# A change to a kernel

A Trainium2 kernel in Tile. Each change is traced through the code before it is run; then its result is given, and at the end why.

## The inputs

From the reference program:

~~~python
kernel_name = 'mk_gnn_preln_d1_gnn_r8_c1a144'
def setup_inputs(seed: int=0):
    np.random.seed(seed)
    _w = jnp.asarray
    def _rec_inputs():
        import jax
        import jax.numpy as jnp
        _gk = jax.random.key(seed)
        x = -0.0005121 + 1.001 * jax.random.normal(jax.random.fold_in(_gk, 1), (12500, 64), jnp.float32)
        _s = jax.random.randint(jax.random.fold_in(_gk, 2), (200000,), 0, 12500, jnp.int32)
        _d = jax.random.randint(jax.random.fold_in(_gk, 3), (200000,), 0, 12500, jnp.int32)
        _loop = jnp.arange(12500, dtype=jnp.int32)
        src = jnp.concatenate([_s, _d, _loop])
        dst = jnp.concatenate([_d, _s, _loop])
        _o = jnp.argsort(dst, stable=True)
        src = src[_o]
        dst = dst[_o]
        edge_attr_32 = -9.77346e-05 + 0.999888 * jax.random.normal(jax.random.fold_in(_gk, 12), (412500, 32), jnp.float32)
        return (x, src, dst, edge_attr_32)
    x, src, dst, edge_attr_32 = _rec_inputs()
    def _L0_gnn_setup():
        import jax, jax.numpy as jnp
        import numpy as np
        N_NODES = 6250
        N_EDGES = 200000
        NODE_DIM = 64
        EDGE_DIM = 32
        UNITS = 64
        def _glorot(key, shape):
            fan_in, fan_out = (shape[0], shape[1])
            lim = jnp.sqrt(6.0 / (fan_in + fan_out))
            return jax.random.uniform(key, shape, jnp.float32, -lim, lim)
        key = jax.random.key(seed)
        ks = jax.random.split(key, 16)
        msg_in = 2 * NODE_DIM + EDGE_DIM
        upd_in = NODE_DIM + UNITS
        return {'node_features': jax.random.normal(ks[0], (N_NODES, NODE_DIM), jnp.float32), 'edge_features': jax.random.normal(ks[1], (N_EDGES, EDGE_DIM), jnp.float32), 'senders': jax.random.randint(ks[2], (N_EDGES,), 0, N_NODES, jnp.int32), 'receivers': jnp.sort(jax.random.randint(ks[3], (N_EDGES,), 0, N_NODES, jnp.int32)), 'W1': _glorot(ks[4], (msg_in, UNITS)), 'b1': jnp.zeros((UNITS,), jnp.float32), 'W2': _glorot(ks[5], (UNITS, UNITS)), 'b2': jnp.zeros((UNITS,), jnp.float32), 'Wa1': _glorot(ks[6], (msg_in, UNITS)), 'ba1': jnp.zeros((UNITS,), jnp.float32), 'Wa2': _glorot(ks[7], (UNITS, 1)), 'ba2': jnp.zeros((1,), jnp.float32), 'Wu1': _glorot(ks[8], (upd_in, UNITS)), 'bu1': jnp.zeros((UNITS,), jnp.float32), 'Wu2': _glorot(ks[9], (UNITS, UNITS)), 'bu2': jnp.zeros((UNITS,), jnp.float32)}
    _L0_gnn_all = _L0_gnn_setup()
    _L0_gnn_in = {k: v for k, v in _L0_gnn_all.items() if k in ('W1', 'b1', 'W2', 'b2', 'Wa1', 'ba1', 'Wa2', 'ba2', 'Wu1', 'bu1', 'Wu2', 'bu2')}
    del _L0_gnn_all
    return {'x': x, 'src': src, 'dst': dst, 'edge_attr_32': edge_attr_32, 'L0_gnn_W1': _L0_gnn_in['W1'], 'L0_gnn_b1': _L0_gnn_in['b1'], 'L0_gnn_W2': _L0_gnn_in['W2'], 'L0_gnn_b2': _L0_gnn_in['b2'], 'L0_gnn_Wa1': _L0_gnn_in['Wa1'], 'L0_gnn_ba1': _L0_gnn_in['ba1'], 'L0_gnn_Wa2': _L0_gnn_in['Wa2'], 'L0_gnn_ba2': _L0_gnn_in['ba2'], 'L0_gnn_Wu1': _L0_gnn_in['Wu1'], 'L0_gnn_bu1': _L0_gnn_in['bu1'], 'L0_gnn_Wu2': _L0_gnn_in['Wu2'], 'L0_gnn_bu2': _L0_gnn_in['bu2']}
~~~

## The kernel

This version passes the check below. Parts that the changes do not touch are left out, as marked.

~~~python
from contextlib import ExitStack
import concourse.bass as bass
import concourse.tile as tile
from concourse import bass_isa, mybir
from concourse._compat import with_exitstack
from concourse.masks import make_identity
F32 = mybir.dt.float32
I32 = mybir.dt.int32
AF = mybir.ActivationFunctionType
ALU = mybir.AluOpType
AX = mybir.AxisListType
ENG = mybir.EngineType
PSUM = bass.MemoryType.PSUM
DRAM = bass.MemoryType.DRAM
P = 128
EP = 128
D = 64
DE = 32
U = 64
C = 2 * U
S1 = U + 1
K = 8
G = 16
R = 32
SHIFT = 8
W = R + SHIFT
WR = 64
H = K // 2
E2 = H * EP
B = 4
ACTS = 6
WINS = 3
NQ = 4
NC = 8
TABLES = 4
RAW = 4
STEP = 24
WARM = 3
ROUND = 12582912.0
WIDE = 128
EPS = 1e-5
NEG = -3.0e38
BIG = 3.0e38
PARTS = [("pair", 4 * C), ("we", C), ("bias", C), ("wu2h", 2 * D), ("wa2", U), ("bu2", D), ("w2b", U), ("wu1a", U), ("wu2", D), ("ba2", 1), ("w_bup", 2 * U), ("bu1", 1)]
HALVED = 3
WHY = "a receiver's number; windows past the last node are padded"
@with_exitstack
def gnn_kernel(ctx: ExitStack, tc: tile.TileContext, n_edges, x, src, dst, dst_row, first, edge,
               weights, out):
    nc = tc.nc
    NB = x.shape[0] // P
    T = src.shape[1]
    NG = T // K
    NP = NB * P
    CB = 14 if NB % 14 == 0 else 2
    full = n_edges // EP
    const = ctx.enter_context(tc.tile_pool(name="const", bufs=1))
    dram = ctx.enter_context(tc.tile_pool(name="dram", bufs=1, space=DRAM))
    ts_d = dram.tile([NP, C], F32, name="ts_d")
    tr_d = dram.tile([NP + WR, C], F32, name="tr_d")
    bu_d = dram.tile([U, NB, P], F32, name="bu_d")
    NT = -(-NB // NC)
    bq_d = dram.tile([NT, P, P // 2 * NC], F32, name="bq_d")
    xb_d = dram.tile([NT, P, NC * D], F32, name="xb_d")
    ident = const.tile([P, P], F32, name="ident")
    make_identity(nc, ident)
    w_all = const.tile([P, sum(n for _, n in PARTS)], F32, name="w_all")
    part, at = {}, 0
# ... lines 69 to 78 left out
    src_full = const.tile([P, T], I32, name="src_sb")
    src_sb = src_full[:EP]
    base_sb = const.tile([1, NG + 1], I32, name="base_sb")
    iota_w = const.tile([P, 2, W], F32, name="iota_w")
    nc.gpsimd.iota(iota_w, pattern=[[-SHIFT, 2], [1, W]], base=0, channel_multiplier=0,
                   allow_small_or_imprecise_dtypes=True)
    iota_p = const.tile([P, 1], F32, name="iota_p")
# ... lines 86 to 88 left out
    real = const.tile([EP, K], F32, name="real")
# ... lines 90 to 92 left out
    unreal = const.tile([EP, K], F32, name="unreal")
    nc.vector.tensor_scalar(unreal, real, 1.0, BIG, op0=ALU.subtract, op1=ALU.mult)
    zero = const.tile([P, P], F32, name="zero")
    nc.vector.memset(zero, 0.0)
    ones = const.tile([P, P], F32, name="ones")
    nc.vector.memset(ones, 1.0)
    starts = list(range(0, NG - 11, B)) + [NG - 11, NG - 9] + list(range(NG - 7, NG))
    NS = len(starts)
    nmax = const.tile([P, NS + 1], F32, name="nmax")
    nc.vector.memset(nmax[:, 0:1], BIG)
    total = const.tile([P, 1], F32, name="total")
    nc.vector.memset(total, 0.0)
    start = const.tile([P, 2], F32, name="start")
    nc.vector.memset(start[:, 0:1], 0.0)
    nc.vector.memset(start[:, 1:2], BIG)
    bases = const.tile([33, NG + 1], I32, name="bases")
    nc.vector.memset(bases[0:1, NG:], 0)
    nc.vector.memset(bases[32:33, NG:], 0)
    acts = [const.tile([EP, K, S1], F32, name=f"acts{i}") for i in range(ACTS)]
    for a in acts:
        nc.vector.memset(a[:, :, U:S1], 1.0)
    wins = [const.tile([P, 2, 2, C], F32, name=f"wins{i}") for i in range(WINS)]
    for w in wins:
        nc.vector.memset(w, 0.0)
    stack = const.tile([2 * D, C], F32, name="stack")
    w2t = const.tile([U, S1], F32, name="w2t")
    w2u = const.tile([S1, 2, U], F32, name="w2u")
    dloc = const.tile([EP, T], F32, name="dloc")
    bj = const.tile([P, NG, 2], F32, name="bj")
    hT = const.tile([2 * D, NB // 2, P], F32, name="hT")
    far = const.tile([EP, 3], F32, name="far")
    wrong = const.tile([EP, 1], I32, name="wrong")
    gather = ctx.enter_context(tc.tile_pool(name="gather", bufs=6))
    with tc.tile_pool(name="node1", bufs=1) as node1, \
            tc.tile_pool(name="node", bufs=2) as node, \
            tc.tile_pool(name="node_ps", bufs=2, space=PSUM) as node_ps:
        x_v = x.rearrange("(p b) d -> p b d", b=NB)
        nc.sync.dma_start(src_full[:, :RAW * K], src[:, :RAW * K])
        raws = [gather.tile([P, K, C], F32, name="gs").rearrange("p k c -> p (k c)").rearrange(
# ... lines 132 to 140 left out
        for c, n in chunks:
            xc = node.tile([P, CB, D], F32, name="xc", bufs=min(len(chunks), 8))[:, :n, :]
# ... lines 143 to 149 left out
        dst_full = node1.tile([P, T], I32, name="dst_sb")
        nc.sync.dma_start(dst_full, dst)
        dst_sb = dst_full[:EP]
        base_full = node1.tile([P, NG], I32, name="base_p")
# ... lines 154 to 156 left out
        pin = tc.keep_in_program_order
        def windows():
# ... lines 159 to 166 left out
            pin(nc.vector.tensor_scalar(bases[32:33, :NG], base_sb[:, :NG], float(W - NP // 2), 0.0,
                                        op0=ALU.add, op1=ALU.max))
            for h in range(2):
                pin(nc.vector.tensor_scalar(bj[:, :, h], base_full, iota_p, float(SHIFT * h),
                                            op0=ALU.add, op1=ALU.add))
            fall = node1.tile([EP, NG - 1], F32, name="fall")
            pin(nc.vector.tensor_tensor(fall, base_p[:, :NG - 1], base_p[:, 1:], ALU.subtract))
            pin(nc.vector.tensor_reduce(far[:, 2:3], fall, AX.X, ALU.max))
        eps = node1.tile([P, 1], F32, name="eps")
        nc.vector.memset(eps, EPS)
        pin(nc.scalar.activation(node1.tile([P, 1], F32, name="spare"), eps, AF.Sqrt))
        xms, sqs, rstds, hs, tss = ({} for _ in range(5))
        def squares(i):
            subtract(i)
            square(i)
        def subtract(i):
            n = chunks[i][1]
            total = node.tile([P, CB], F32, name="total")[:, :n]
            pin(nc.vector.tensor_reduce(total, xcs[i], AX.X, ALU.add))
            xm = xms[i] = xcs[i]
            pin(nc.vector.scalar_tensor_tensor(xm, total[:, :, None].to_broadcast([P, n, D]), -1.0 / D,
                                               xcs[i], op0=ALU.mult, op1=ALU.add))
        def square(i):
            n = chunks[i][1]
            sq = sqs[i] = node.tile([P, CB, D], F32, name="sq", bufs=3)[:, :n, :]
            pin(nc.scalar.activation(sq, xms[i], AF.Square))
        def totals(i):
            n = chunks[i][1]
            rstd = rstds[i] = node.tile([P, CB], F32, name="rstd")[:, :n]
            pin(nc.vector.tensor_reduce(rstd, sqs.pop(i), AX.X, ALU.add))
        def deviation(i):
            pin(nc.scalar.activation(rstds[i], rstds[i], AF.Sqrt, bias=eps, scale=1.0 / D))
        def normal(i):
            n = chunks[i][1]
            rstd = rstds.pop(i)
            pin(nc.vector.reciprocal(rstd, rstd))
            h = hs[i] = node.tile([P, CB, D], F32, name="h")[:, :n, :]
            pin(nc.vector.scalar_tensor_tensor(h, xms.pop(i), 0.0,
                                               rstd[:, :, None].to_broadcast([P, n, D]),
                                               op0=ALU.max, op1=ALU.mult))
        def transpose(i):
            c, nn = chunks[i]
            h = hs.pop(i)
            pts = []
            for b in range(0, nn, 8):
                n = min(8, nn - b)
                pt = node_ps.tile([P, 4, P], F32, name="pt")
                for k in range(n // 2):
                    pin(nc.tensor.transpose(pt[:, k, :], h[:, b + 2 * k:b + 2 * k + 2, :], ident))
                q = (c + b) // 2
                pin(nc.scalar.copy(hT[:, q:q + n // 2, :], pt[:, :n // 2, :]))
        def rows_of(pn, r, c, m):
            for k in range(m // 2):
                for h in range(2):
                    rows = slice(h * D, (h + 1) * D)
                    pin(nc.tensor.matmul(pn[:, h, k, :], hT[rows, c // 2 + k, :],
                                         w_pair[rows, r, h * C:(h + 1) * C], start=True, stop=True))
        def senders(i, first, last):
            c, nn = chunks[i]
            last = min(last, nn)
            if first == 0:
                tss[i] = node.tile([P, CB, C], F32, name="ts")[:, :nn, :]
            ts = tss[i]
            for b in range(first, last, 8):
                m = min(8, last - b)
                pn = node_ps.tile([P, 2, 4, C], F32, name="pn", bufs=3)
                rows_of(pn, 0, c + b, m)
                pin(nc.scalar.copy(ts[:, b:b + m, :].rearrange("p (k h) c -> p h k c", h=2), pn[:, :, :m // 2, :]))
            if last == nn:
                pin(nc.sync.dma_start(
                    ts_d.rearrange("(p b) f -> p b f", b=NB)[:, c:c + nn, :], tss.pop(i)))
        def products():
            w2t_ps = node_ps.tile([P, 4, P], F32, name="pt")[:U, 0, :S1]
            pin(nc.tensor.transpose(w2t_ps, w2b, ident[:S1, :S1]))
            pin(nc.scalar.copy(w2t, w2t_ps))
            w2u_ps = node_ps.tile([P, 4, P], F32, name="pt")[:S1, 0, :U]
            pin(nc.tensor.matmul(w2u_ps, w2t, wu1a, start=True, stop=True))
            pin(nc.scalar.copy(w2u, w2u_ps[:, None, :].to_broadcast([S1, 2, U])))
            for w in wins:
                for r in range(2):
                    rows = slice(WR + r * DE, WR + (r + 1) * DE)
                    pin(nc.scalar.copy(w[rows, :, r, :], we[rows, None, :].to_broadcast([DE, 2, C])))
        RD = 2 * K
        raw_sum, raw_dev = ([node1.tile([P, RD], F32, name=f"{k}{a}") for a in range(RAW // 2)]
# ... lines 251 to 253 left out
        def raw_center(a):
            pin(nc.vector.tensor_reduce(raw_sum[a], flats[a], AX.X, ALU.add))
            pin(nc.vector.scalar_tensor_tensor(flats[a], raw_sum[a][:, :, None].to_broadcast([P, RD, D]), -1.0 / D,
                                               flats[a], op0=ALU.mult, op1=ALU.add))
            sq = raw_sq[a] = node_ps.tile([P, 2, 4, C], F32, name="pn", bufs=3).rearrange(
                "p h k c -> p (h k c)").rearrange("p (r d) -> p r d", d=D)
            pin(nc.scalar.activation(sq, flats[a], AF.Square))
        def raw_total(a):
            pin(nc.vector.tensor_reduce(raw_dev[a], raw_sq.pop(a), AX.X, ALU.add))
            pin(nc.scalar.activation(raw_dev[a], raw_dev[a], AF.Sqrt, bias=eps, scale=1.0 / D))
        def raw_normal(a):
            pin(nc.vector.reciprocal(raw_dev[a], raw_dev[a]))
            pin(nc.vector.scalar_tensor_tensor(flats[a], flats[a], 0.0, raw_dev[a][:, :, None].to_broadcast([P, RD, D]),
                                               op0=ALU.max, op1=ALU.mult))
        def raw_turn(a):
            for r in range(2):
                pt = node_ps.tile([P, 4, P], F32, name="pt")
                for k in range(4):
                    pin(nc.tensor.transpose(pt[:, k, :], raws[a][:, r, 2 * k:2 * k + 2, :], ident))
                pin(nc.scalar.copy(raws[a][:, r, :, :], pt))
# ... lines 274 to 278 left out
        for i in range(nch + 1):
# ... lines 280 to 285 left out
            if i < nch:
                deviation(i)
            if i >= 2 and chunks[i - 2][1] > 8:
                senders(i - 2, 8, CB)
            if i + 2 < nch:
# ... lines 291 to 304 left out
        for c, nn in chunks:
            if c in raw_work:
                raw_work[c]()
            tr = node.tile([P, CB, C], F32, name="tr")[:, :nn, :]
            for b in range(0, nn, 8):
                n = min(8, nn - b)
                pn = node_ps.tile([P, 2, 4, C], F32, name="pn", bufs=3)
# ... lines 312 to 323 left out
def tile_bias(tc, c, first, v, work, ps, bus):
    nc = tc.nc
    pin = tc.keep_in_program_order
    m = min(NC, v["NB"] - c)
    if first:
        bus[c] = work.tile([U, P * NC], F32, name="bu", bufs=1)[:, :P * m]
    elif m <= 4:
        return
    i = 0 if first else 4
    n = min(4, m - i)
    pb = ps.tile([P, 4, P], F32, name="mt")[:, :n // 2, :]
    pin(nc.tensor.matmul(pb, v["w_bup"], v["hT"][:, (c + i) // 2:(c + i + n) // 2, :], start=True, stop=True))
    to = bus[c].rearrange("u (h p b) -> u h p b", h=2, b=m)
    for b in range(i, i + n):
        r = b % 2
        if b >= i + 2 and m // 2 > 1:
            continue
        q = 2 if m // 2 > 1 else 1
        rows = slice(r * U, (r + 1) * U)
        pin(nc.vector.tensor_scalar(
            to[:, :, :, b:b + 2 * q - 1:2],
            pb[rows, (b - i) // 2:(b - i) // 2 + q, :].rearrange("u q (h p) -> u h p q", h=2),
            v["bu1"][rows], None, op0=ALU.add))
def tile_bias_out(tc, c, v, bus):
    m = min(NC, v["NB"] - c)
    for h in range(2):
        tc.nc.sync.dma_start(v["bq_d"][c // NC, h * U:(h + 1) * U, :P // 2 * m],
                             bus[c][:, h * P // 2 * m:(h + 1) * P // 2 * m])
def halves(ap, c, n, h, NB):
    return ap.rearrange("(h p b) d -> h p b d", h=2, b=NB)[h, :, c:c + n, :].rearrange("p (k i) d -> p k (i d)", k=2)
def tile_rest(tc, c, step, v, work, rest):
    nc = tc.nc
    n = min(NC, v["NB"] - c)
    if step == 0:
        xt = rest[c] = work.tile([P, 4 * P], F32, name="xt", bufs=1)[:, :n * D]
        for h in range(2):
            nc.sync.dma_start(xt[:, h * n // 2 * D:(h + 1) * n // 2 * D], halves(v["x"], c, n, h, v["NB"]))
    elif step == 1:
        xv = rest[c].rearrange("p (b d) -> p b d", d=D)
        tc.keep_in_program_order(
            nc.vector.tensor_tensor(xv, xv, v["bu2_r"][:, None, :].to_broadcast([P, n, D]), ALU.add))
    else:
        nc.sync.dma_start(v["xb_d"][c // NC, :, :n * D], rest.pop(c))
def one_pass(tc, n_edges, v):
    nc = tc.nc
    NB, T, NG, NP, NT = (v[k] for k in ("NB", "T", "NG", "NP", "NT"))
# ... lines 370 to 376 left out
    AHEAD = 2
    starts, NS, nmax, total, start, ones, bases, acts, wins, stack, w2u = (
        v[k] for k in ("starts", "NS", "nmax", "total", "start", "ones", "bases", "acts", "wins",
                       "stack", "w2u"))
    batch = [sum(1 for i in starts if i <= g) - 1 for g in range(NG)]
    size = [e - i for i, e in zip(starts, starts[1:] + [NG])]
    pin = tc.keep_in_program_order
    with ExitStack() as ctx:
        keep = ctx.enter_context(tc.tile_pool(name="keep", bufs=1))
        NH = NP // 2
        sums = keep.tile([P, NH + 2 * W], F32, name="sums")
        stand = keep.tile([P, NH + 2 * W], F32, name="stand")
        base_lo, base_hi = bases[0:1], bases[32:33]
        scale = keep.tile([P, NS], F32, name="scale")
        inv = keep.tile([P, 1], F32, name="inv")
        eos = [keep.tile([P, NQ * H * P], F32, name=f"eo{i}") for i in range(2)]
        dbs = keep.tile([P, NQ * H * P], F32, name="dbs")
        hT = v["hT"].rearrange("d b p -> d (b p)")
        with tc.tile_pool(name="work2", bufs=2) as work2, \
                tc.tile_pool(name="small", bufs=3) as small, \
                tc.tile_pool(name="pre_ps", bufs=AHEAD + 1, space=PSUM) as pre_ps, \
                tc.tile_pool(name="one_ps", bufs=1, space=PSUM) as one_ps:
            pes, gss, lgs, ps_, psums, sps, pps, ees, mts, sms = ({} for _ in range(10))
            at_sp, at_lo, at_hi, bus, rest = {}, {}, {}, {}, {}
            tr_w = bass.AP(tensor=tr_d.tensor, offset=tr_d.offset,
                           ap=[[C, NP + WR - SHIFT], [SHIFT * C, 2], [1, C]])
            def registers(g, engine, at, base=base_sb, top=NP - 1):
                n = min(NQ, NG + (base is not base_sb) - g)
                _, regs = nc.values_load_multi_w_load_instructions(
                    base[0:1, g:g + n], engines=[engine], min_val=0, max_val=top,
                    skip_runtime_bounds_check_because=WHY)
                for i in range(n):
                    at[g + i] = regs[i]
            def load(g):
                t = g * K
                if g % NQ == 0:
                    registers(g, ENG.SP, at_sp)
                full = None if g < RAW else gather.tile([P, K, C], F32, name="gs")
                gss[g] = full
                for j in range(0 if g < RAW else K):
                    rows = WIDE if j == 3 else EP
                    nc.gpsimd.indirect_dma_start(
                        out=full[:rows, j, :], out_offset=None, in_=ts_d[:, :],
                        in_offset=bass.IndirectOffsetOnAxis(ap=src_full[:rows, t + j:t + j + 1], axis=0))
                if g % NQ == 0:
                    n = min(NQ, NG - g) * E2
                    eo = eos[g // NQ % 2]
                    i = g // NQ % 2
                    db = dbs[i * WR:(i + 1) * WR].bitcast(I32)
                    for i in range(g, min(g + NQ, NG)):
                        e = slice((i - g) * E2, (i - g + 1) * E2)
                        ees[i] = eo[:, e], db[:, e]
                    nc.sync.dma_start(eo[WR:, :n],
                                      edge[:, g * E2:g * E2 + n])
                    for r in range(2):
                        nc.sync.dma_start(
                            db[r * R:(r + 1) * R, :n],
                            bass.AP(tensor=dst_row.tensor, offset=dst_row[r:r + 1, g * E2:].offset,
                                    ap=[[0, R], [1, n]]))
                eo, db = ees.pop(g)
                win = wins[g % WINS]
                for r in range(2):
                    nc.sync.dma_start(win[r * R:(r + 1) * R, :, r, :],
                                      tr_w[bass.ds(at_sp[g], R), :, :])
                for h in range(2):
                    e = slice(h * E2 // 2, (h + 1) * E2 // 2)
                    pin(nc.vector.tensor_scalar(eo[:WR, e], db[:, e], bj[g // NQ % 2 * WR:(g // NQ % 2 + 1) * WR, g, h:h + 1], None,
                                                op0=ALU.is_equal))
                pe = pes[g] = pre_ps.tile([P, K, C], F32, name="pe")[:EP]
                for q in range(H):
                    pin(nc.tensor.matmul(pe[:, 2 * q:2 * q + 2, :], eo[:, q * EP:(q + 1) * EP],
                                         win[:, q // 2, :, :], start=True,
                                         stop=g >= RAW))
                    if g < RAW:
                        turned = v["raws"][g // 2][:, g % 2].rearrange("p k d -> p (k d)")
                        pin(nc.tensor.matmul(pe[:, 2 * q:2 * q + 2, :], turned[:, q * EP:(q + 1) * EP],
                                             v["w_pair"][:, 0], start=False, stop=True))
            def begin(g):
                gs = gss.pop(g)
                sm = sms[g] = work2.tile([EP, K, C], F32, name="sm", bufs=2)
                if g < RAW:
                    pin(nc.vector.tensor_copy(sm, pes[g]))
                else:
                    pin(nc.vector.tensor_tensor(sm, pes[g], gs, ALU.add))
                pin(nc.scalar.activation(pes[g], sm, AF.Tanh))
            def end(g, then=None):
                s = batch[g]
                if g == starts[s]:
                    lgs[s] = small.tile([EP, B * K], F32, name="lg")
                gs, th = sms.pop(g), pes.pop(g)
                def message():
                    pin(nc.vector.scalar_tensor_tensor(acts[g % ACTS][:, :, 0:U], th[:, :, U:C], 1.0,
                                                       gs[:, :, U:C], op0=ALU.add, op1=ALU.mult))
                if g < NG - 1:
                    message()
                att = th[:, :, 0:U]
                pin(nc.vector.scalar_tensor_tensor(att, th[:, :, 0:U], 1.0, gs[:, :, 0:U],
                                                   op0=ALU.add, op1=ALU.mult))
                pin(nc.vector.tensor_tensor(att, att, wa2[:EP, None, :].to_broadcast([EP, K, U]),
                                            ALU.mult))
                k = (g - starts[s]) * K
                pin(nc.vector.tensor_reduce(lgs[s][:, k:k + K], att, AX.X, ALU.add))
                if then:
                    then()
                if g == starts[s] + size[s] - 1:
                    mts[s] = top(s)
                if g == NG - 1:
                    message()
            def top(s):
                n = size[s] * K
                lg = lgs[s]
                pin(nc.vector.tensor_tensor(lg[:, :n], lg[:, :n], ba2_c[:EP].to_broadcast([EP, n]), ALU.add))
                if s == NS - 1:
                    pin(nc.vector.tensor_tensor(lg[:, n - K:n], lg[:, n - K:n], real, ALU.mult))
                    pin(nc.vector.tensor_tensor(lg[:, n - K:n], lg[:, n - K:n], unreal, ALU.add))
                mx = small.tile([EP, 1], F32, name="mx")
                pin(nc.vector.tensor_reduce(mx, lg[:, :n], AX.X, ALU.max))
                mt = one_ps.tile([P, 4, P], F32, name="mt")[:, 0, :EP]
                pin(nc.tensor.transpose(mt, mx.to_broadcast([EP, P]), ident[:EP, :EP]))
                return mt
            def weigh(s):
                n = size[s] * K
                gm = small.tile([P, 1], F32, name="gm")
                pin(nc.vector.tensor_reduce(gm, mts.pop(s), AX.X, ALU.max, negate=True))
                pin(nc.vector.tensor_tensor(nmax[:, s + 1:s + 2], gm, nmax[:, s:s + 1], ALU.min))
                fall = small.tile([P, 1], F32, name="fall")
                pin(nc.vector.tensor_tensor(fall, nmax[:, s + 1:s + 2], nmax[:, s:s + 1], ALU.subtract))
                pin(nc.scalar.activation(scale[:, s:s + 1], fall, AF.Exp))
                p = ps_[s] = small.tile([EP, B * K], F32, name="p")
                psum = small.tile([EP, 1], F32, name="psum")
                pin(nc.scalar.activation(p[:, :n], lgs.pop(s)[:, :n], AF.Exp, bias=nmax[:EP, s + 1:s + 2],
                                         accum_out=psum))
                psums[s] = psum
            bank = one_ps.tile([P, 4, P], F32, name="sp").rearrange("p k c -> p (k c)")
# ... lines 511 to 513 left out
            def by_node(g):
                k = (g - starts[batch[g]]) * K
                wt = work2.tile([EP, K, W], F32, name="wt")
                p = ps_[batch[g]]
                pin(nc.vector.tensor_tensor(
                    same.rearrange("p (r h) w -> p r h w", r=2), iota_ps[:, :, None, :].to_broadcast([EP, 2, H, W]),
                    dloc[:, g * K:(g + 1) * K].rearrange("p (r h) -> p r h", r=2)[:, :, :, None].to_broadcast(
                        [EP, 2, H, W]), ALU.is_equal))
                pin(nc.vector.tensor_tensor(wt, same, p[:, k:k + K, None].to_broadcast([EP, K, W]), ALU.mult))
                sp = sps[g] = bank[:S1, :W]
                for j in range(K):
                    pin(nc.tensor.matmul(sp, acts[g % ACTS][:, j, :], wt[:, j, :],
                                         start=j == 0, stop=j == K - 1))
            def out_of(g):
                sp = sps[g]
                ss = sps[g] = work2.tile([S1, W], F32, name="ss")
                pin(nc.vector.tensor_copy(ss, sp))
            def project(g):
                pp = pps[g] = one_ps.tile([P, 4, P], F32, name="mt")[:, 0, :W]
                pin(nc.tensor.matmul(pp, w2u.rearrange("s h u -> s (h u)"), sps.pop(g),
                                     start=True, stop=True))
            def put(g, part=None):
                if g % NQ == 0 and g not in at_lo:
                    registers(g, ENG.DVE, at_lo, base_lo, NH + W)
                    registers(g, ENG.DVE, at_hi, base_hi, NH + W)
                s = batch[g]
                for h, at in enumerate((at_lo, at_hi)):
                    rows, cols = slice(h * U, (h + 1) * U), bass.ds(at[g], W)
                    if part != "stand":
                        pp = pps[g]
                        if g == starts[s]:
                            pin(nc.vector.scalar_tensor_tensor(sums[rows, cols], sums[rows, cols],
                                                               scale[rows, s:s + 1], pp[rows],
                                                               op0=ALU.mult, op1=ALU.add))
                        else:
                            pin(nc.vector.tensor_tensor(sums[rows, cols], sums[rows, cols], pp[rows],
                                                        ALU.add))
                    if part != "sums":
                        pin(nc.vector.tensor_copy(stand[rows, cols],
                                                  nmax[rows, s + 1:s + 2].to_broadcast([U, W])))
            assert NB % 2 == 0 and NT <= 13
            bs, xs, spare = {}, {}, {}
            def width(t):
                return min(NC, NB - t * NC)
            def inputs(t):
                n = P // 2 * NC
                if t < 8:
                    i = (t // 4 + (NG - 1) // NQ + 1) % 2
                    bs[t], xs[t] = eos[i][:, t % 4 * n:(t % 4 + 1) * n], hT[:, t * n:(t + 1) * n]
                else:
                    gs = gather.tile([P, K, C], F32, name="gs").rearrange("p k c -> p (k c)")
                    bs[t], xs[t] = gs[:, :n], gs[:, n:]
                m = width(t)
                bs[t], xs[t] = bs[t][:, :P // 2 * m], xs[t][:, :m * D]
                nc.sync.dma_start(bs[t], bq_d[t, :, :P // 2 * m])
                nc.sync.dma_start(xs[t], xb_d[t, :, :m * D])
            at, weighed = [None, None], [0]
            def weigh_upto(s):
                while weighed[0] <= s:
                    weigh(weighed[0])
                    weighed[0] += 1
            def totals(s):
                pin(nc.vector.scalar_tensor_tensor(total[:EP], total[:EP], scale[:EP, s:s + 1], psums.pop(s),
                                                   op0=ALU.mult, op1=ALU.add))
            def sum_up(g):
                one, two = at
                if one is not None:
                    out_of(one)
                yield
                if two is not None:
                    put(two)
                yield
                if one is not None:
                    project(one)
                if g is not None:
                    s = batch[g]
                    weigh_upto(s)
                    if g == starts[s]:
                        totals(s)
                    by_node(g)
                at[:] = g, one
                yield
            for g in range(AHEAD):
                load(g)
            done = 0
            for g in range(NG):
                more = None
                if done <= g - B - 1 or g >= NG - 14 and done < g - 3 or g >= NG - 8 and done < g - 2 or \
                        g >= NG - 6 and done < g - 1 or g >= NG - 4 and done < g:
                    more, done = sum_up(done), done + 1
                if more and g == NG - 1:
                    next(more)
                begin(g)
                if more and g < NG - 1:
                    next(more)
                if g < 4:
                    w = -(-(NH + 2 * W) // 4)
                    for k, table in enumerate((sums, stand)):
                        piece = table[:, g * w:min((g + 1) * w, NH + 2 * W)]
                        pin(nc.scalar.activation(
                            piece, start[:, k:k + 1].to_broadcast([P, piece.shape[1]]), AF.Copy))
                if more:
                    next(more)
                if g + AHEAD < NG:
                    load(g + AHEAD)
                t, r = divmod(g - 16, STEP)
                if 0 <= t < NT and r in (1, 5):
                    tile_bias(tc, t * NC, r == 1, v, work2, one_ps, bus)
                if more:
                    next(more)
                if g == NG - 1:
                    break
                end(g)
                if batch[g] and g == starts[batch[g]]:
                    weigh_upto(batch[g] - 1)
                if g in (NG - 15, NG - 9, NG - 7, NG - 5):
                    for _ in sum_up(done):
                        pass
                    done += 1
                    if g == starts[batch[g]] + size[batch[g]] - 1:
                        weigh_upto(batch[g])
                for t in {NG - 5: [0, 1], NG - 4: [2, 3], NG - 2: range(4, NT)}.get(g, []):
                    inputs(t)
                if g == min(30, NG):
                    pin(nc.vector.tensor_reduce(far[:, 0:1], dloc, AX.X, ALU.max))
                    pin(nc.vector.tensor_scalar(far[:, 0:1], far[:, 0:1], -float(R - 1), None,
                                                op0=ALU.add))
                if g == min(40, NG):
                    pin(nc.vector.tensor_reduce(far[:, 1:2], dloc, AX.X, ALU.min, negate=True))
                if g == min(46, NG):
                    worst = small.tile([EP, 1], F32, name="worst", bufs=1)
                    pin(nc.vector.tensor_reduce(worst, far, AX.X, ALU.max))
                    worst_ps = one_ps.tile([P, 4, P], F32, name="mt")[:EP, 0, :EP]
                    pin(nc.tensor.transpose(worst_ps, worst.to_broadcast([EP, EP]), ident[:EP, :EP]))
                if g == min(47, NG):
                    pin(nc.vector.tensor_reduce(worst, worst_ps, AX.X, ALU.max))
                    pin(nc.vector.tensor_scalar(wrong, worst, 0.0, None, op0=ALU.is_gt))
                if 0 <= t < NT:
                    if r == 7:
                        tile_bias_out(tc, t * NC, v, bus)
                    elif r in (0, 3, 6):
                        tile_rest(tc, t * NC, r // 3, v, work2, rest)
            tc.mark_branch_hint_location("again", "LikelyTaken",
                                         engines=[ENG.SP, ENG.DVE, ENG.PE, ENG.Activation])
            def factors():
                fac = stand[:, W:W + NH]
                pin(nc.scalar.activation(fac, fac, AF.Exp, bias=last, scale=-1.0))
            two, one = at[1], at[0]
            end(NG - 1, then=lambda: put(two))
            out_of(one)
            weigh_upto(NS - 1)
            totals(NS - 1)
            project(one)
            put(one, "stand")
            put(NG - 1, "stand")
            last = nmax[:, NS:NS + 1]
            factors()
            by_node(NG - 1)
            put(one, "sums")
            free = [work2.tile([P, K, C], F32, name="sm", bufs=2).rearrange("p k c -> p (k c)") for _ in range(2)]
            free.append(hT[:, 8 * P // 2 * NC:8 * P // 2 * NC + K * C])
            uts, outs = ([f[:, i * P // 2 * NC:(i + 1) * P // 2 * NC] for f in free] for i in range(2))
            free_ps = [pre_ps.tile([P, K, C], F32, name="pe").rearrange("p k c -> p (k c)") for _ in range(3)]
            sv, fv = (t[:, W:W + NH].rearrange("f (p b) -> f p b", b=NB) for t in (sums, stand))
            pos = {}
            def first(t):
                n = width(t)
                ut, at = uts[t % 3][:, :P // 2 * n], slice(t * NC, t * NC + n)
                pin(nc.vector.scalar_tensor_tensor(ut.rearrange("u (p b) -> u p b", b=n), sv[:, :, at], inv,
                                                   fv[:, :, at], op0=ALU.mult, op1=ALU.mult))
                pin(nc.gpsimd.tensor_tensor(ut, ut, bs.pop(t), ALU.add))
            def silu(t):
                ut = uts[t % 3][:, :P // 2 * width(t)]
                pin(nc.scalar.activation(ut, ut, AF.Silu))
            def second(t):
                n = width(t) // 2
                uv = uts[t % 3][:, :P * n].rearrange("u (m i) -> u i m", i=n)
                po = pos[t] = free_ps[t % 3][:, :H * 2 * D].rearrange("p (i h d) -> p i h d", h=2, d=D)[:, :n]
                for i in range(n):
                    pin(nc.tensor.matmul(po[:, i, :, :], uv[:, i], wu2h, start=True, stop=True))
            def rest(t):
                n = width(t)
                res = outs[t % 3][:, :n * D]
                rv, xv = (a.rearrange("p (h i d) -> p i h d", h=2, d=D) for a in (res, xs.pop(t)))
                pin(nc.vector.tensor_tensor(rv, pos.pop(t), xv, ALU.add))
                for h in range(2):
                    nc.sync.dma_start(halves(v["out"], t * NC, n, h, NB), res[:, h * n // 2 * D:(h + 1) * n // 2 * D])
            all_ps = one_ps.tile([P, 4, P], F32, name="mt")[:, 0, :]
            pin(nc.tensor.matmul(all_ps[:, 0:1], ones, total, start=True, stop=True))
# ... lines 703 to 707 left out
            put(NG - 1, "sums")
            for t in range(NT + 2):
                if t < NT:
                    first(t)
                if 1 <= t <= NT:
                    silu(t - 1)
                    second(t - 1)
# ... lines 715 to 718 left out
def general(tc, n_edges, v, dst):
    nc = tc.nc
    NB, T, NG, NP, CB, full = (v[k] for k in ("NB", "T", "NG", "NP", "CB", "full"))
# ... lines 722 to 725 left out
    with ExitStack() as ctx:
        keep = ctx.enter_context(tc.tile_pool(name="keep_g", bufs=1))
        act_d = dram.tile([EP, T, S1], F32, name="act_d")
        sum_d = [dram.tile([NP + P, S1], F32, name=f"sum_d{r}") for r in range(TABLES)]
        before = keep.tile([EP, EP], F32, name="before")
        nc.vector.memset(before, 1.0)
        nc.gpsimd.affine_select(before, before, pattern=[[-1, EP]], compare_op=ALU.is_gt, fill=0.0,
                                base=0, channel_multiplier=1)
        spare = keep.tile([EP, 1], F32, name="spare")
        nc.gpsimd.iota(spare, pattern=[[0, 1]], base=NP, channel_multiplier=1,
                       allow_small_or_imprecise_dtypes=True)
        dst_sb = keep.tile([EP, T], I32, name="dst_g")
        nc.sync.dma_start(dst_sb, dst)
        dstf = keep.tile([EP, T], F32, name="dstf")
        nc.vector.tensor_copy(dstf, dst_sb)
        logit = keep.tile([EP, T], F32, name="logit")
        zero = keep.tile([P, 9 * S1], F32, name="zero_g")
# ... lines 743 to 749 left out
        with tc.tile_pool(name="bu_g", bufs=2) as work:
            for t in range(v["NT"]):
                m = min(NC, NB - t * NC)
                raw = work.tile([U, 2, P // 2 * NC], F32, name="raw_g")
                for h in range(2):
                    nc.sync.dma_start(raw[:, h, :P // 2 * m], v["bq_d"][t, h * U:(h + 1) * U, :P // 2 * m])
                bu = work.tile([U, NC, P], F32, name="bu_g")[:, :m, :]
                for h in range(2):
                    nc.scalar.copy(bu[:, :, h * P // 2:(h + 1) * P // 2],
                                   raw[:, h, :P // 2 * m].rearrange("u (p b) -> u b p", b=m))
                nc.sync.dma_start(bu_d[:, t * NC:t * NC + m, :], bu)
        with tc.tile_pool(name="gather_g", bufs=2) as gather, \
                tc.tile_pool(name="edge_g", bufs=2) as work, \
                tc.tile_pool(name="edge_g_ps", bufs=2, space=PSUM) as edge_ps:
            for g in range(0, T, G):
                ng = min(G, T - g)
                et = work.tile([DE, 2, G // 2 * EP], F32, name="et")
# ... lines 767 to 769 left out
                act = work.tile([EP, G, S1], F32, name="act")
                nc.vector.memset(act[:, :, U:S1], 1.0)
                for k in range(0, ng, K):
                    gs = gather.tile([EP, K, C], F32, name="gs_g")
                    gd = gather.tile([EP, K, C], F32, name="gd_g")
                    for j in range(K):
                        t = g + k + j
                        for to, table, idx in ((gs, ts_d, src_sb), (gd, tr_d, dst_sb)):
                            nc.gpsimd.indirect_dma_start(
                                out=to[:, j, :], out_offset=None, in_=table[:, :],
                                in_offset=bass.IndirectOffsetOnAxis(ap=idx[:, t:t + 1], axis=0))
                    pe = edge_ps.tile([P, K, C], F32, name="pe_g")[:EP]
                    for j in range(K):
                        nc.tensor.matmul(pe[:, j, :], et[:, j % 2, (k + j) // 2 * EP:((k + j) // 2 + 1) * EP],
                                         w_edge[:DE],
                                         start=True, stop=True)
                    nc.vector.tensor_tensor(gs, gs, gd, ALU.add)
                    nc.vector.tensor_tensor(gs, pe, gs, ALU.add)
                    nc.scalar.activation(act[:, k:k + K, 0:U], gs[:, :, U:C], AF.Silu, scale=2.0)
                    att = work.tile([EP, K, U], F32, name="att_g")
                    nc.scalar.activation(att, gs[:, :, 0:U], AF.Silu, scale=2.0)
                    nc.vector.tensor_tensor(att, att, wa2[:EP, None, :].to_broadcast([EP, K, U]), ALU.mult)
                    nc.vector.tensor_reduce(logit[:, g + k:g + k + K], att, AX.X, ALU.add)
# ... lines 793 to 798 left out
        top = keep.tile([P, 1], F32, name="top")
        nc.vector.memset(top, NEG)
        nc.vector.tensor_reduce(top[:EP], logit, AX.X, ALU.max)
        top_all = keep.tile([P, 1], F32, name="top_all")
        nc.gpsimd.partition_all_reduce(top_all, top, P, bass_isa.ReduceOp.max)
        nc.vector.tensor_scalar(top_all, top_all, -1.0, None, op0=ALU.mult)
        nc.scalar.activation(logit, logit, AF.Exp, bias=top_all[:EP])
        total = keep.tile([P, 1], F32, name="total_g")
        nc.vector.memset(total, 0.0)
        nc.vector.tensor_reduce(total[:EP], logit, AX.X, ALU.add)
        inv = keep.tile([P, 1], F32, name="inv_g")
        nc.gpsimd.partition_all_reduce(inv, total, P, bass_isa.ReduceOp.add)
        nc.vector.reciprocal(inv, inv)
        with tc.tile_pool(name="sums_g", bufs=2) as work, \
                tc.tile_pool(name="sums_g_ps", bufs=2, space=PSUM) as sums_ps:
            for g in range(0, T, G):
                ng = min(G, T - g)
                act = work.tile([EP, G, S1], F32, name="act")
                nc.sync.dma_start(act[:, :ng, :], act_d[:, g:g + ng, :])
                for k in range(0, ng, K):
                    t = g + k
                    mine = dstf[:, t:t + K]
                    row = sums_ps.tile([P, K, P], F32, name="row")[:EP, :, :EP]
# ... lines 822 to 824 left out
                    same = work.tile([EP, K, EP], F32, name="same")
                    nc.vector.tensor_tensor(same, row, mine[:, :, None].to_broadcast([EP, K, EP]), ALU.is_equal)
                    weight = work.tile([EP, K, EP], F32, name="weight")
# ... lines 828 to 830 left out
                    later = work.tile([EP, K], F32, name="later")
                    nc.vector.tensor_reduce(later, same, AX.X, ALU.max)
                    away = work.tile([EP, K], F32, name="away")
                    nc.vector.tensor_scalar(away, mine, -1.0, spare, op0=ALU.mult, op1=ALU.add)
                    nc.vector.tensor_tensor(away, away, later, ALU.mult)
                    to = work.tile([EP, K], I32, name="to")
                    nc.vector.tensor_tensor(to, away, mine, ALU.add)
                    ps = sums_ps.tile([P, K, P], F32, name="ps_g")[:EP]
# ... lines 839 to 841 left out
                    sm = work.tile([EP, K, S1], F32, name="sm")
                    nc.scalar.copy(sm, ps[:, :, :S1])
                    for j in range(K):
                        nc.gpsimd.indirect_dma_start(
                            out=sum_d[(t + j) % TABLES][:, :],
                            out_offset=bass.IndirectOffsetOnAxis(ap=to[:, j:j + 1], axis=0),
                            in_=sm[:, j, :], in_offset=None, compute_op=ALU.add)
        x_v = v["x"].rearrange("(p b) d -> p b d", b=NB)
        out_v = v["out"].rearrange("(p b) d -> p b d", b=NB)
        sum_v = [s[:NP, :].rearrange("(p b) f -> p b f", b=NB) for s in sum_d]
        with tc.tile_pool(name="upd_g", bufs=2) as work, \
                tc.tile_pool(name="upd_g_ps", bufs=2, space=PSUM) as upd_ps:
            for c in range(0, NB, CB):
                part = work.tile([P, TABLES, CB, S1], F32, name="part")
# ... lines 856 to 859 left out
                xc = work.tile([P, CB, D], F32, name="xc_g")
                nc.sync.dma_start(xc, x_v[:, c:c + CB, :])
                res = work.tile([P, CB, D], F32, name="res_g")
                for b in range(0, CB, 4):
                    n = min(4, CB - b)
                    pa = upd_ps.tile([S1, 4, P], F32, name="pa")
                    for i in range(n):
                        nc.tensor.transpose(pa[:, i, :], part[:, 0, b + i, :], ident)
                    sT = work.tile([S1, 4, P], F32, name="sT")
                    nc.vector.tensor_copy(sT[:, :n, :], pa[:, :n, :])
                    pg = upd_ps.tile([U, 4, P], F32, name="pg")
                    nc.tensor.matmul(pg[:, :n, :], w2b, sT[:, :n, :], start=True, stop=True)
                    aT = work.tile([U, 4, P], F32, name="aT")
                    nc.vector.tensor_scalar(aT[:, :n, :], pg[:, :n, :], inv[:U], None, op0=ALU.mult)
                    pu = upd_ps.tile([U, 4, P], F32, name="pu_g")
                    nc.tensor.matmul(pu[:, :n, :], wu1a, aT[:, :n, :], start=True, stop=True)
                    uT = work.tile([U, 4, P], F32, name="uT_g")
                    bb = work.tile([U, 4, P], F32, name="bb_g")
# ... lines 878 to 880 left out
                    po = upd_ps.tile([P, 4, D], F32, name="po_g")
# ... lines 882 to 887 left out
_WEIGHTS = ["W1", "b1", "W2", "b2", "Wa1", "ba1", "Wa2", "ba2", "Wu1", "bu1", "Wu2", "bu2"]
def _laid_out(w):
    import numpy as np
    first = np.concatenate([w["Wa1"], w["W1"]], axis=1)
    part = {k: np.zeros((P, n), np.float32) for k, n in PARTS}
    for r in range(2):
        for h in range(2):
            at = (2 * r + h) * C
            part["pair"][h * D:(h + 1) * D, at:at + C] = first[r * D:(r + 1) * D]
    for r in (0, 64, 96):
        part["we"][r:r + DE] = first[2 * D:]
    part["bias"][:] = np.concatenate([w["ba1"], w["b1"]])
    for h in range(2):
        part["wu2h"][h * U:(h + 1) * U, h * D:(h + 1) * D] = w["Wu2"]
    part["wa2"][:] = w["Wa2"].reshape(-1)
    part["bu2"][:] = w["bu2"]
    part["ba2"][:] = w["ba2"]
    for r in range(2):
        part["w_bup"][r * D:(r + 1) * D, r * U:(r + 1) * U] = w["Wu1"][:D]
    part["bu1"][:, 0] = np.tile(w["bu1"], 2)
    part["w2b"][:S1] = np.concatenate([w["W2"], w["b2"][None]])
    part["wu1a"][:U] = w["Wu1"][D:]
    part["wu2"][:U] = w["Wu2"]
    return np.concatenate([part[k] for k, _ in PARTS], axis=1)
def kernel(x, src, dst, edge_attr_32, **weights):
    import numpy as np
    import concourse.bacc as bacc
    from concourse.bass_utils import run_bass_kernel_spmd
    x, src, dst, edge = (np.asarray(a) for a in (x, src, dst, edge_attr_32))
    n, e = x.shape[0], src.shape[0]
    nb = -(-n // P)
    t = -(-e // (EP * K)) * K
    def padded(a, rows, mode="constant"):
        return np.pad(a, [(0, rows - a.shape[0])] + [(0, 0)] * (a.ndim - 1), mode=mode)
    dst_row = padded(dst, t * EP, "edge")
    arrays = {
        "x": padded(x, nb * P),
        "src": padded(np.ascontiguousarray(padded(src, t * EP).reshape(t, EP).T), P),
        "dst": padded(np.ascontiguousarray(dst_row.reshape(t, EP).T), P),
        "dst_row": np.ascontiguousarray(dst_row.reshape(t // 2, 2, EP).transpose(1, 0, 2).reshape(2, -1)),
        "first": np.ascontiguousarray(dst_row[None, ::EP * K]),
        "edge": np.ascontiguousarray(
            padded(edge, t * EP).reshape(t // 2, 2, EP, DE).transpose(1, 3, 0, 2).reshape(2 * DE, -1)),
    }
    arrays["weights"] = _laid_out({w: np.asarray(weights[f"L0_gnn_{w}"]) for w in _WEIGHTS})
    arrays = {f"in_{k}_dram": v for k, v in arrays.items()}
    nc = bacc.Bacc("TRN2", target_bir_lowering=False, num_devices=1)
    args = [nc.dram_tensor(k, v.shape, mybir.dt.from_np(v.dtype), kind="ExternalInput").ap()
            for k, v in arrays.items()]
    out = nc.dram_tensor("out_0_dram", (nb * P, D), F32, kind="ExternalOutput").ap()
    with tile.TileContext(nc) as tc:
        gnn_kernel(tc, e, *args, out)
    r = run_bass_kernel_spmd(nc, [arrays], core_ids=[0])
    return r.results[0]["out_0_dram"][:n]
~~~

## The check

Each version is built for the chip and then run in the instruction-level simulator with its race detector on. The run must end, and the outputs must be finite and agree with the reference within bounds. A version can fail by a data race, a semaphore race, a deadlock, NaN or inf, wrong values, a read of memory that it has not written, or a refusal by the build. The simulator fills memory that was never written with NaN and refuses most reads of bytes that still belong to an earlier tile. Tile gives a tile its slot at its first write; tiles of one tag take their slots in the order in which the code first writes them, while other ready work may be reordered; a deadlock over slots is found when the kernel is built.

## Change 1, to the kernel above

~~~diff
--- before.py
+++ after.py
@@ -37,6 +37,7 @@
 STEP = 24
 WARM = 3
 ROUND = 12582912.0
+RING = 8192
 WIDE = 128
 EPS = 1e-5
 NEG = -3.0e38
@@ -397,6 +398,7 @@
                 tc.tile_pool(name="pre_ps", bufs=AHEAD + 1, space=PSUM) as pre_ps, \
                 tc.tile_pool(name="one_ps", bufs=1, space=PSUM) as one_ps:
             pes, gss, lgs, ps_, psums, sps, pps, ees, mts, sms = ({} for _ in range(10))
+            ths = {}
             at_sp, at_lo, at_hi, bus, rest = {}, {}, {}, {}, {}
             tr_w = bass.AP(tensor=tr_d.tensor, offset=tr_d.offset,
                            ap=[[C, NP + WR - SHIFT], [SHIFT * C, 2], [1, C]])
@@ -453,17 +455,19 @@
                                              v["w_pair"][:, 0], start=False, stop=True))
             def begin(g):
                 gs = gss.pop(g)
-                sm = sms[g] = work2.tile([EP, K, C], F32, name="sm", bufs=2)
+                sm = sms[g] = work2.tile([EP, K, C], F32, name="sm", bufs=3)
                 if g < RAW:
                     pin(nc.vector.tensor_copy(sm, pes[g]))
                 else:
                     pin(nc.vector.tensor_tensor(sm, pes[g], gs, ALU.add))
-                pin(nc.scalar.activation(pes[g], sm, AF.Tanh))
+                th = ths[g] = work2.tile([EP, K, C], F32, name="th", bufs=2)
+                pin(nc.scalar.activation(th, sm, AF.Tanh))
             def end(g, then=None):
                 s = batch[g]
                 if g == starts[s]:
                     lgs[s] = small.tile([EP, B * K], F32, name="lg")
-                gs, th = sms.pop(g), pes.pop(g)
+                gs, th = sms.pop(g), ths.pop(g)
+                pes.pop(g)
                 def message():
                     pin(nc.vector.scalar_tensor_tensor(acts[g % ACTS][:, :, 0:U], th[:, :, U:C], 1.0,
                                                        gs[:, :, U:C], op0=ALU.add, op1=ALU.mult))
@@ -598,8 +602,8 @@
             done = 0
             for g in range(NG):
                 more = None
-                if done <= g - B - 1 or g >= NG - 14 and done < g - 3 or g >= NG - 8 and done < g - 2 or \
-                        g >= NG - 6 and done < g - 1 or g >= NG - 4 and done < g:
+                if done <= g - B - 2 or g >= NG - 13 and done < g - 4 or g >= NG - 7 and done < g - 3 or \
+                        g >= NG - 5 and done < g - 2 or g >= NG - 3 and done < g - 1 or g == NG - 1:
                     more, done = sum_up(done), done + 1
                 if more and g == NG - 1:
                     next(more)
@@ -617,21 +621,26 @@
                 if g + AHEAD < NG:
                     load(g + AHEAD)
                 t, r = divmod(g - 16, STEP)
-                if 0 <= t < NT and r in (1, 5):
-                    tile_bias(tc, t * NC, r == 1, v, work2, one_ps, bus)
+                if 0 <= t < NT and r in (2, 6):
+                    tile_bias(tc, t * NC, r == 2, v, work2, one_ps, bus)
                 if more:
                     next(more)
                 if g == NG - 1:
                     break
-                end(g)
-                if batch[g] and g == starts[batch[g]]:
+                for e in range(max(g - 1, 0), g):
+                    end(e)
+                    if batch[e] and e == starts[batch[e]]:
+                        weigh_upto(batch[e] - 1)
+                if g == NG - 2:
                     weigh_upto(batch[g] - 1)
-                if g in (NG - 15, NG - 9, NG - 7, NG - 5):
+                    end(g)
+                if g in (NG - 14, NG - 8, NG - 6, NG - 4, NG - 2):
                     for _ in sum_up(done):
                         pass
                     done += 1
-                    if g == starts[batch[g]] + size[batch[g]] - 1:
-                        weigh_upto(batch[g])
+                    e = g - (g < NG - 2)
+                    if e == starts[batch[e]] + size[batch[e]] - 1:
+                        weigh_upto(batch[e])
                 for t in {NG - 5: [0, 1], NG - 4: [2, 3], NG - 2: range(4, NT)}.get(g, []):
                     inputs(t)
                 if g == min(30, NG):
@@ -670,7 +679,7 @@
             factors()
             by_node(NG - 1)
             put(one, "sums")
-            free = [work2.tile([P, K, C], F32, name="sm", bufs=2).rearrange("p k c -> p (k c)") for _ in range(2)]
+            free = [work2.tile([P, K, C], F32, name="sm", bufs=3).rearrange("p k c -> p (k c)") for _ in range(2)]
             free.append(hT[:, 8 * P // 2 * NC:8 * P // 2 * NC + K * C])
             uts, outs = ([f[:, i * P // 2 * NC:(i + 1) * P // 2 * NC] for f in free] for i in range(2))
             free_ps = [pre_ps.tile([P, K, C], F32, name="pe").rearrange("p k c -> p (k c)") for _ in range(3)]
@@ -931,7 +940,8 @@
     }
     arrays["weights"] = _laid_out({w: np.asarray(weights[f"L0_gnn_{w}"]) for w in _WEIGHTS})
     arrays = {f"in_{k}_dram": v for k, v in arrays.items()}
-    nc = bacc.Bacc("TRN2", target_bir_lowering=False, num_devices=1)
+    nc = bacc.Bacc("TRN2", target_bir_lowering=False, num_devices=1,
+                   dynamic_dma_scratch_size=RING)
     args = [nc.dram_tensor(k, v.shape, mybir.dt.from_np(v.dtype), kind="ExternalInput").ap()
             for k, v in arrays.items()]
     out = nc.dram_tensor("out_0_dram", (nb * P, D), F32, kind="ExternalOutput").ap()
~~~

### Trace

1. The diff, hunk by hunk.
- `RING = 8192`, passed at the end as `dynamic_dma_scratch_size`: the SBUF carveout for the GpSimd descriptor rings.
- `ths = {}`: a new dictionary.
- `begin`: tag `sm` goes to 3 slots; new SBUF tag `th` ([128, 8, 128] fp32, 2 slots) takes the Tanh output in place of PSUM tile `pe`.
- `end`: reads `ths.pop(g)`, drops `pes.pop(g)`.
- The `sum_up` condition is shifted by one trip; `g == NG - 1` is added.
- `tile_bias` moves to r = 2, 6 (PSUM tag `mt`, tag `bu`).
- `end` is delayed one trip; two `end` calls at NG-2; five extra `sum_up` calls; `weigh_upto` indices move.
- `free` tiles: `bufs=3` on `sm`.

2. Sizes. NB = 98, T = 3224, NG = 403, NT = 13, NH = 6272. `starts` = 0, 4, ..., 388, 392, 394, 396, 397, ..., 402. Batches 98 and 99 hold two groups; batch 100 is group 396, up to batch 106 for group 402.

3. Tag `th`. `activation(th, sm, AF.Tanh)` writes all of it before `end` reads it. Trip g runs `begin(g)` then `end(g-1)`, so th(g-1) and th(g) are live; th(g) takes the slot of th(g-2), released by `end(g-2)` in trip g-1. Two slots are enough. Tag `sm` has the same lifetimes with three slots. At the tail `message()` of `end(402)` releases the last `sm` before `first(0)` writes `free`.

4. Operands in `end`. `th` and `gs` are now both SBUF inputs, both starting at partition 0; `wa2[:EP]` is [128, 64] from partition 0. The Trainium skill, "VectorE: DVE Perf Modes", restricts two SBUF inputs only when their start partitions differ. `att` in place covers columns 0:U, and the late `message()` at 402 reads U:C, untouched. PSUM `pe` is now released after `begin`; bank count stays 3×2 + `mt` + `sp` = 8.

5. Main `sum_up` schedule. `done <= g - 6` first holds at g = 6, so trip g handles group g-6. Is `lgs` complete when `weigh_upto(batch[done])` runs? Trip 6: group 0, batch 0; end(3) ran in trip 4, and trip 5 (e = 4 = start) ran `weigh_upto(0)`. Middle: trip 4s+6 needs batch s, whose last `end(4s+3)` is in trip 4s+4. Satisfied.

6. Does `acts[g % 6]` get overwritten before `by_node` reads it? `by_node(g-6)` sits in the third `next(more)` of trip g; the slot is next written by `end(g)`, in trip g+1. In trip g, `end(g-1)` overwrites the slot of group g-7, read in trip g-1. Order holds.

7. Tail, group handled per trip. Trip 388: 382. Trip 389: 383, end(388), weigh 96, extra 384 (batch 96), done = 385. Trip 390: `385 < 386` gives 385; trips 391 to 394 give 386 to 389 (batch 97 topped in trip 392, weighed in 393 by the call for 388). Trip 395: 390, end(394), weigh 98, extra 391. Trip 396: `392 < 393`, 392; end(395) makes mts[99]. Trip 397: 393, end(396) makes mts[100], weigh 99, extra 394, then e = 396 ends its batch, weigh 100. Trip 398: 395, end(397). Trip 399: 396, end(398), weigh 101, extra 397, weigh 102. Trip 400: `398 < 399`, 398; end(399). Trip 401: 399 (weigh 103), end(400), `weigh_upto(104)`, end(401), extra 400, weigh 105. Trip 402: 401. After the loop `two, one` = 400, 401, as the tail expects. No group is skipped and no `mts.pop` misses.

8. PSUM tag `mt` has one slot (`one_ps`, `bufs=1`), shared by `top`, `project`, `tile_bias`, `worst_ps` and `all_ps`. Each tile's reader must precede the next tile's readers on the pinned Vector stream. Middle, batch s: trip 4s+4 has project then `top(s)`. Trip 4s+5: `put(two)` reads pp, then `project(one)` writes a new `mt`, and only afterwards `weigh_upto(s)` reads mt(top s). Does that close a cycle? The project matmul waits for the `tensor_reduce(gm, mts.pop(s), ...)` on Vector. Between them on Vector are `by_node` and `end`, none of which read the new pp. On PE, `by_node` matmuls queue behind the project; `end` needs none of them. `begin(g)` needs `pe(g)`, loaded two trips earlier.

9. Step 8 misses the earlier pp. The pp projected in trip 4s+4 is read by `put(two)` in trip 4s+5, and `top(s)` is written after it; the transpose waits for that put, which needs only `scale` and `nmax` of an older batch. PE meanwhile stalls before load(g+2) of trip 4s+5, needed only by `begin` two trips on. The original code has this shape shifted by one; here it resolves on the lines traced.

10. `tile_bias` at r = 2: g = 18, 42, ...; r = 6: g = 22. Both are 2 mod 4, that is trip 4s+6, after weigh(s) in trip 4s+5. `pb` follows the pp of trip 4s+5, read by `put(two)` in the second `next`, before `tile_bias`; its own readers follow at once. Last call: t = 12, g = 306 (m = 2, second half returns). `tile_bias_out` at r = 7 still follows r = 6. `worst_ps` at g = 46 is read at the end of trip 47; the pp of trip 47 waits for it, and `end(46)` has no top (batch 11 ends at 47, topped in trip 48).

11. Tail `mt` order. Trip 397: pp(392), top(100), then extra: `out_of(393)`, `put(392)`, project(393), weigh(100). top(99) from trip 396 is weighed after end(396) in trip 397. Sequence: pp(391) [396], top99 [396], pp(392) [397], top100. top99 is read by weigh(99), after `end(396)` on Vector; end(396) feeds top100 and needs nothing behind project(392) on PE. `put(392)` comes after weigh(99). `out_of(393)` in the extra needs the `by_node(393)` matmuls, behind project(392) on PE, which waits for weigh(99), earlier on Vector. Then PE: top100 transpose waits for put(392), after out_of(393), whose matmuls precede top100. Resolves. Trip 399: the main call for 396 projects 395 behind top101, weighed after end(398); same shape. Trip 401: weigh 103 follows project(398); top104, weighed at once but behind pp(398), read by `put(398)` only in the extra `sum_up`. Vector order: end(400), weigh(104), end(401), `out_of(399)`, `put(398)`.

12. That is a cycle. `weigh_upto(batch[g] - 1)` at g = 401 issues the pinned Vector `tensor_reduce` of mt(top104). The top104 transpose needs the single `mt` slot, held by pp(398) from `project(one)` in the third `next` of trip 401 (one = 398, handled in trip 400). pp(398) is released by `put(398)`, pinned on Vector after weigh(104). No schedule breaks it.

13. Remaining places. SBUF grows by 4 KiB (`sm`) + 8 KiB (`th`), less 8 KiB if the scratch halves from 16 KiB; no total is formed here. Whether 8192 bytes hold the gather descriptors, the Trainium skill does not say.

14. Weighing. The slot cycle of step 12 holds on every schedule and is found at build. A space refusal is possible but not shown. The forecast is a deadlock over tag `mt` at trip 401.

Verdict before the run: it deadlocks (chance of passing: 6 in 100).

### Result

The version deadlocked.

~~~text
DeadlockException: Deadlock detected!
Tile mt_30134 (needed by I-30135, InstMatmult from kernel.py::499) is waiting for a slot of tag 'mt' (without tag= or offset=, a tile's tag is its name) of pool 'one_ps' (bufs=1); all of that tag's slots are held by mt_30103.
If the tiles on a line above must be live at the same time, raise bufs= for their tag or give some of them another tag.
  line 948, in kernel: with tile.TileContext(nc) as tc:
~~~

## Trying a fix

Step 12 found it. Line 499 is the transpose in `top`; mt_30134 is the tile of top(104), and the holder mt_30103 is pp(398). One repair is to issue `put(398)` before `weigh(104)`; running the extra `sum_up(400)` between `end(400)` and `end(401)` does so.

~~~diff
--- before.py
+++ after.py
@@ -632,14 +632,13 @@
                     if batch[e] and e == starts[batch[e]]:
                         weigh_upto(batch[e] - 1)
-                if g == NG - 2:
-                    weigh_upto(batch[g] - 1)
-                    end(g)
                 if g in (NG - 14, NG - 8, NG - 6, NG - 4, NG - 2):
                     for _ in sum_up(done):
                         pass
                     done += 1
-                    e = g - (g < NG - 2)
+                    e = g - 1
                     if e == starts[batch[e]] + size[batch[e]] - 1:
                         weigh_upto(batch[e])
+                if g == NG - 2:
+                    end(g)
                 for t in {NG - 5: [0, 1], NG - 4: [2, 3], NG - 2: range(4, NT)}.get(g, []):
                     inputs(t)
~~~

The order over `mt` becomes pp(398), top(104), pp(399), top(105), pp(400). In trip 401 `put(398)` precedes `weigh(104)`; in trip 402 `put(399)` precedes `weigh(105)`, which is no longer issued in trip 401. `end(402)` calls `put(400)` before top(106). The other extra calls keep `e = g - 1`. What remains in doubt is the halved descriptor scratch. Passing is the likelier outcome. Chance of passing: 83 in 100.

The patched version passed the check.

The run confirms that the order now builds and that the check's values agree; the patched version was not run on a chip. It cures the fault and keeps the change: `th`, three `sm` slots, `RING` and the delayed `end` calls. It gives up weighing batches 104 and 105 in trip 401 ahead of `put(398)` and `put(399)`. No other printed place needs mending.

## Why change 1 failed

Rule, from the message and the code: tag `mt` has one slot, so a new `mt` tile cannot be written until its holder's readers have run, and `pin` keeps those readers in program order on VectorE. Before the change, whenever a `pp` was written ahead of a `top`, the `put` that reads it was issued before that batch's `weigh`, and for the last batch before the `top` itself.

On a chip. The build stops while the instructions are being ordered, so no program exists and nothing reaches a chip.

The trace in hindsight. Step 12 decided it, on the VectorE order for trip 401 set out in step 11 and the group count of step 7.

The start partition of `wa2` in step 4, and the claim in step 8 that `by_node` reads no `pp`, rest partly on left-out lines (`wa2`, `same`). The message confirms the tag, the pool and the transpose in `top`, but gives no group numbers; those come from the code. The run showed no second fault. The patched version keeps `th`, three `sm` slots and `RING = 8192`, which settles the space and scratch doubts of step 13 for the build and the simulator only.

To carry over. When a change moves calls in a pipeline whose stages share a one-slot tag and whose instructions are pinned in program order, list that tag's tiles in write order for one steady round of trips and for every trip whose order differs, such as the last ones. For each, check that the holder's last reader is issued before the next tile's first reader on the same engine.
